# A change to a kernel

A Trainium2 kernel in Tile for eight cores. Each change is traced through the code before it is run; then its result is given, and at the end why.

## The inputs

From the reference program:

~~~python
kernel_name = 'mk_seq_postln_d1_jaxref_r4_2717a1'
~~~

The reference program's inputs, by name, type and shape, before any split over the cores:

~~~text
L0_attn_x: bfloat16 [16, 1024, 256]
L0_attn_Wq: bfloat16 [256, 256]
L0_attn_bq: bfloat16 [256]
L0_attn_Wk: bfloat16 [256, 256]
L0_attn_bk: bfloat16 [256]
L0_attn_Wv: bfloat16 [256, 256]
L0_attn_bv: bfloat16 [256]
L0_attn_Wo: bfloat16 [256, 256]
L0_attn_bo: bfloat16 [256]
L0_ffn_W1: bfloat16 [1024, 256]
L0_ffn_b1: bfloat16 [1024]
L0_ffn_W2: bfloat16 [256, 1024]
L0_ffn_b2: bfloat16 [256]
~~~

## The kernel

This version passes the check below.

~~~python
import math
import numpy as np
import ml_dtypes
import concourse.bass as bass
from concourse import mybir
BF = mybir.dt.bfloat16
F32 = mybir.dt.float32
AF = mybir.ActivationFunctionType
OP = mybir.AluOpType
AX = mybir.AxisListType
PSUM = bass.MemoryType.PSUM
B, S, D, H, HD, DFF = 2, 1024, 256, 16, 16, 1024
EPS_LN = 1e-5
EPS_Q = 1e-5
ALPHA = 1.5
VW = 32
RATE = 0.78
WARM = 0.95
LIM = 100
def input_shard_spec():
    return {"L0_attn_x": (("core_a", "core_b", "hbm"), None, None)}
def _tables():
    inv = 1.0 / 10000.0 ** (np.arange(0, HD, 2, dtype=np.float32) / HD)
    fr = np.outer(np.arange(S, dtype=np.float32), inv.astype(np.float32))
    cos, sin = np.cos(fr), np.sin(fr)
    j = (np.arange(128) % HD) // 2
    sign = np.where(np.arange(128) % 2 == 0, -1.0, 1.0)
    ct = cos[:, j].T.astype(np.float32)
    st = (sin[:, j].T * sign[:, None]).astype(np.float32)
    tab = np.stack([ct.reshape(128, 2, 512), st.reshape(128, 2, 512)], axis=2)
    return np.ascontiguousarray(tab.reshape(128, 2048))
def _selectors():
    p = np.arange(128)
    r = p % 32
    sel = np.zeros((128, 8 + 128), np.float32)
    for par in range(2):
        own = (r // 16) == par
        slot = r == (16 if par == 0 else 0)
        sel[:, par * 4 + 0] = own
        sel[:, par * 4 + 1] = slot
        sel[:, par * 4 + 2] = ~slot
        sel[:, par * 4 + 3] = slot
        for i in range(128):
            if own[i]:
                sel[i, 8 + (i // 32) * 32 + (16 if par == 0 else 0)] = -ALPHA / 256.0
    return sel
def kernel(tc, ins, outs):
    nc = tc.nc
    x_d = ins["L0_attn_x"]
    out_d = outs[0]
    bf = ml_dtypes.bfloat16
    idm_np = np.zeros((128, 256), np.float32)
    idm_np[:, 0:128] = np.eye(128)
    idm_np[np.arange(128) ^ 1, 128 + np.arange(128)] = 1.0
    idm_d = nc.inline_tensor(idm_np.astype(bf), name="c_idm")
    tab_d = nc.inline_tensor(_tables(), name="c_tab")
    sel_d = nc.inline_tensor(_selectors(), name="c_sel")
    cols = [0.0]
    def width(ap):
        n = 1
        for d in ap.shape[1:]:
            n *= d
        return n
    def mm(out, lhsT, rhs, **kw):
        cols[0] += width(out) * lhsT.shape[0] / 128
        return nc.tensor.matmul(out, lhsT, rhs, **kw)
    def tp(out, in_, ident):
        cols[0] += width(out)
        return nc.tensor.transpose(out, in_, ident)
    import contextlib
    es = contextlib.ExitStack()
    with es:
        const = es.enter_context(tc.tile_pool(name="const", bufs=1))
        big = es.enter_context(tc.tile_pool(name="big", bufs=1))
        work = es.enter_context(tc.tile_pool(name="work", bufs=2))
        ptp = es.enter_context(tc.tile_pool(name="ptp", bufs=3))
        small = es.enter_context(tc.tile_pool(name="small", bufs=4))
        ps_s = es.enter_context(tc.tile_pool(name="ps_s", bufs=1, space=PSUM))
        ps_o = es.enter_context(tc.tile_pool(name="ps_o", bufs=1, space=PSUM))
        ps_m = es.enter_context(tc.tile_pool(name="ps_m", bufs=2, space=PSUM))
        idm = const.tile([128, 2, 128], BF, name="idm")
        nc.scalar.dma_start(out=idm[:], in_=idm_d[:, :].rearrange("p (r e) -> p r e", r=2))
        ident, swap = idm[:, 0, :], idm[:, 1, :]
        wT = {nm: const.tile([128, 2, D], BF, name=f"wT_{nm}") for nm in ("q", "k", "v", "o")}
        xs = [[big.tile([128, 4, D], BF, name=f"xs{b}{n}") for n in range(2)] for b in range(B)]
        xT = [[big.tile([128, 2, 512], BF, name=f"xT{b}{n}") for n in range(2)] for b in range(B)]
        w1T = const.tile([128, 2, DFF], BF, name="w1T")
        w2T = const.tile([128, 8, D], BF, name="w2T")
        ffw = work.tile([128, 4, 2048], BF, name="ev", bufs=1)
        def load_w(nm):
            nc.sync.dma_start_transpose(out=wT[nm][:], in_=ins[f"L0_attn_W{nm}"][:, :])
        def load_x(b, n):
            nc.sync.dma_start_transpose(out=xT[b][n][:], in_=x_d[b, n * 512:(n + 1) * 512, :])
        tab = [const.tile([128, 2, 512], F32, name=f"tab{n}") for n in range(2)]
        bcol = const.tile([128, 3, 2], BF, name="bcol")
        sel = const.tile([128, 8 + 128], F32, name="sel")
        tab_v = tab_d[:, :].rearrange("p (n r s) -> p n r s", n=2, r=2)
        load_x(0, 0)
        load_w("k")
        load_w("q")
        nc.scalar.dma_start(out=sel[:], in_=sel_d[:, :])
        for hf in range(2):
            nc.scalar.dma_start(out=tab[0][:, :, hf * 256:(hf + 1) * 256], in_=tab_v[:, 0, :, hf * 256:(hf + 1) * 256])
        for i, nm in ((0, "q"), (1, "k")):
            nc.gpsimd.dma_start(out=bcol[:, i, :], in_=ins[f"L0_attn_b{nm}"][:].rearrange("(m p) -> p m", p=128))
        load_w("v")
        load_x(0, 1)
        nc.sync.dma_start(out=tab[1][:], in_=tab_v[:, 1])
        load_w("o")
        nc.sync.dma_start_transpose(out=ffw[:, 0, :].rearrange("p (c f) -> p c f", c=2), in_=ins["L0_ffn_W1"][:, :])
        nc.sync.dma_start_transpose(out=ffw[:, 1, :].rearrange("p (f d) -> p f d", f=8), in_=ins["L0_ffn_W2"][:, :])
        for n in range(2):
            load_x(1, n)
        for b in range(B):
            for n in range(2):
                nc.sync.dma_start(out=xs[b][n][:], in_=x_d[b, n * 512:(n + 1) * 512, :].rearrange("(t p) d -> p t d", p=128))
        zeros = work.tile([128, 512], BF, name="rope0")
        nc.vector.memset(zeros[:], 0.0)
        warm = const.tile([128, 1], F32, name="warm")
        nc.vector.memset(warm[:], 0.0)
        nc.scalar.preload_act_table_set("natural_log_exp_and_others")
        nc.scalar.activation(out=warm[:], in_=warm[:], func=AF.Exp)
        epsln = const.tile([128, 1], F32, name="epsln")
        nc.vector.memset(epsln[:], EPS_LN)
        ones_row = const.tile([1, 128], BF, name="ones_row")
        nc.gpsimd.memset(ones_row[:], 1.0)
        ones_sq = const.tile([128, 128], F32, name="ones_sq")
        nc.gpsimd.memset(ones_sq[:], 1.0)
        mhalf = const.tile([128, 2], F32, name="mhalf")
        nc.gpsimd.memset(mhalf[:], -0.5)
        V, kT, qT = [], [], []
        for b in range(B):
            v_ = [big.tile([128, 2, H, VW], BF, name=f"V{b}{t}") for t in range(4)]
            for t in v_:
                nc.gpsimd.memset(t[:, :, :, HD + 1:VW], 0.0)
                nc.gpsimd.memset(t[:, :, :, HD:HD + 1], 1.0)
            V.append(v_)
            kT.append([[big.tile([128, 512], BF, name=f"kT{b}{g}{n}") for n in range(2)] for g in range(4)])
            qT.append([[big.tile([128, 512], BF, name=f"qT{b}{g}{n}") for n in range(2)] for g in range(4)])
        nc.gpsimd.dma_start(out=bcol[:, 2, :], in_=ins["L0_attn_bv"][:].rearrange("(m p) -> p m", p=128))
        b1c = const.tile([128, 8], BF, name="b1c")
        nc.gpsimd.dma_start(out=b1c[:], in_=ins["L0_ffn_b1"][:].rearrange("(m p) -> p m", p=128))
        rows = const.tile([1, 2, D], BF, name="rows")
        nc.gpsimd.dma_start(out=rows[:, 0, :], in_=ins["L0_attn_bo"][:].rearrange("(o d) -> o d", o=1))
        nc.gpsimd.dma_start(out=rows[:, 1, :], in_=ins["L0_ffn_b2"][:].rearrange("(o d) -> o d", o=1))
        def msb():
            return ps_m.tile([128, 512], F32, name="ms")
        def msbf(shape):
            return ps_m.tile(shape, BF, name="ms")
        def scratch(dt=F32):
            k = turn[0] = (turn[0] + 1) % 4
            if k % 2:
                return ps_m.tile([128, 512 if dt is F32 else 1024], dt, name="ms")[:, 0:512]
            return ps_s.tile([128, 3 - k // 2, 512 if dt is F32 else 1024], dt, name=f"sc{k // 2}")[:, 0, 0:512]
        def scratch_sc(dt):
            turn[0] = 1 if turn[0] in (0, 3) else 3
            return scratch(dt)
        turn = [3]
        def heat(n, src=None):
            ps = ps_o.tile([128, 512], F32, name="acc")
            for _ in range(n):
                mm(ps[:], zeros[:, 0:128] if src is None else ident, zeros[:] if src is None else src, start=True, stop=True)
        bias2 = const.tile([128, 2, 2, 2], F32, name="bias2")
        def prep_bias():
            ps = msb()
            for r in range(2):
                mm(ps[:, r * 4:r * 4 + 4], idm[:, r, :], bcol[:, 0:2, :].rearrange("p i m -> p (i m)"), start=True, stop=True)
            nc.vector.tensor_copy(out=bias2[:].rearrange("p i r m -> p r i m"), in_=ps[:, 0:8].rearrange("p (r i m) -> p r i m", r=2, i=2))
        bvb = const.tile([128, 2, 128], BF, name="bvb")
        bo_bc = const.tile([128, D], F32, name="bo_bc")
        b2_bc = const.tile([128, D], F32, name="b2_bc")
        def prep_rows():
            for c in range(2):
                nc.gpsimd.tensor_copy(out=bvb[:, c, :], in_=bcol[:, 2, c:c + 1].to_broadcast([128, 128]))
            yield -2
            ps = msb()
            for c in range(2):
                mm(ps[:, 0:D], bvb[:, c, :], wT["o"][:, c, :], start=(c == 0), stop=False)
            mm(ps[:, 0:D], ones_row[:], rows[:, 0, :], start=False, stop=True)
            nc.vector.tensor_copy(out=bo_bc[:], in_=ps[:, 0:D])
            yield 1
            ps = msb()
            mm(ps[:, 0:D], ones_row[:], rows[:, 1, :], start=True, stop=True)
            nc.vector.tensor_copy(out=b2_bc[:], in_=ps[:, 0:D])
            yield 1
        comp = {}
        def stat(nm, m, r, c):
            return (wR if r else wT)[nm][:, c, m * 128:(m + 1) * 128]
        wR = {nm: const.tile([128, 2, D], BF, name=f"wR_{nm}") for nm in ("q", "k")}
        def prep_rot(nm, m, copy):
            dst, src = [t[:].rearrange("p c (m e t) -> p c m e t", m=2, t=2)[:, :, m] for t in (wR[nm], wT[nm])]
            for t in range(2):
                copy(out=dst[:, :, :, t], in_=src[:, :, :, 1 - t])
        def proj(b, nm, m, n, early=False):
            i = 0 if nm == "q" else 1
            cp = work.tile([128, 512], BF, name=f"cp_{nm}{m}{n}", bufs=1)
            comp[(b, nm, m, n)] = cp
            ab = []
            for r in range(2):
                ps = scratch() if early is True else msb()[:]
                for c in range(2):
                    mm(ps, stat(nm, m, r, c), xT[b][n][:, c, :], start=(c == 0), stop=(c == 1))
                t = work.tile([128, 512], F32, name=f"rope{r}")
                nc.vector.scalar_tensor_tensor(out=t[:], in0=ps, scalar=bias2[:, i, r, m:m + 1], in1=tab[n][:, r, :], op0=OP.add, op1=OP.mult)
                ab.append(t)
                if r == 0:
                    yield 1
            eng = nc.vector if early and nm == "q" else nc.gpsimd
            eng.tensor_tensor(out=cp[:], in0=ab[0][:], in1=ab[1][:], op=OP.add)
            yield 1
        def k_split(b, m, par, n, eng=None):
            (eng or nc.gpsimd).tensor_scalar(out=kT[b][m * 2 + par][n][:], in0=comp[(b, "k", m, n)][:], scalar1=sel[:, par * 4:par * 4 + 1], scalar2=sel[:, par * 4 + 1:par * 4 + 2], op0=OP.mult, op1=OP.add)
        wsel = {}
        def wsel_piece(b, m, early=False):
            ks = small.tile([128, 1], F32, name="ks")
            if early:
                junk = work.tile([128, 256], BF, name="aq1", bufs=1)
                nc.scalar.activation(out=junk[:], in_=comp[(b, "k", m, 0)][:, 0:256], func=AF.Abs, accum_out=ks[:])
            else:
                nc.vector.tensor_reduce(out=ks[:], in_=comp[(b, "k", m, 0)][:, 0:256], axis=AX.X, op=OP.add, apply_absolute_value=True)
            w = work.tile([128, 128], BF, name=f"wsel{m}", bufs=1)
            nc.vector.tensor_scalar(out=w[:], in0=sel[:, 8:136], scalar1=ks[:], scalar2=None, op0=OP.mult)
            wsel[(b, m)] = w
        absq = {}
        def abs_piece(b, m, n, early=False):
            aq = work.tile([128, 512], BF, name=f"aq{n}", bufs=1)
            cq = comp[(b, "q", m, n)]
            if early:
                nc.scalar.activation(out=aq[:], in_=cq[:], func=AF.Abs)
            else:
                nc.vector.tensor_scalar(out=aq[:].bitcast(mybir.dt.int16), in0=cq[:].bitcast(mybir.dt.int16), scalar1=0x7FFF, scalar2=None, op0=OP.bitwise_and)
            absq[(b, m, n)] = aq
        def q_split(b, m, n, pars=(0, 1)):
            ps = msb()[:]
            mm(ps, wsel[(b, m)][:], absq[(b, m, n)][:], start=True, stop=True)
            for par in pars:
                nc.vector.scalar_tensor_tensor(out=qT[b][m * 2 + par][n][:], in0=ps, scalar=sel[:, par * 4 + 3:par * 4 + 4], in1=comp[(b, "q", m, n)][:], op0=OP.mult, op1=OP.add)
        def v_piece(b, t2):
            ps = msb()
            for u in range(2):
                t = t2 * 2 + u
                for c in range(2):
                    mm(ps[:, u * D:(u + 1) * D], xT[b][t // 4][:, c, (t % 4) * 128:(t % 4 + 1) * 128], wT["v"][:, c, :], start=(c == 0), stop=(c == 1))
            nc.vector.tensor_copy(out=V[b][t2][:, :, :, 0:HD], in_=ps[:].rearrange("p (u h d) -> p u h d", u=2, d=HD))
        def quant(src, n, nm):
            s = small.tile([128, 2], F32, name="gs")
            flat = ffw[:, src, :]
            for hf in range(2):
                nc.vector.tensor_reduce(out=s[:, hf:hf + 1], in_=flat[:, hf * 1024:(hf + 1) * 1024], axis=AX.X, op=OP.add, apply_absolute_value=True)
                yield -1 - 2 * hf
            ps = msb()
            mm(ps[:, 0:2], ones_sq[:], s[:], start=True, stop=True)
            th = const.tile([128, 4], F32, name=f"th_{nm}")
            nc.vector.tensor_reduce(out=th[:, 2:3], in_=ps[:, 0:2], axis=AX.X, op=OP.add)
            nc.vector.tensor_scalar(out=th[:, 0:1], in0=th[:, 2:3], scalar1=0.5 / n, scalar2=0.5 * EPS_Q, op0=OP.mult, op1=OP.add)
            nc.vector.tensor_scalar(out=th[:, 1:2], in0=th[:, 0:1], scalar1=-1.0, scalar2=None, op0=OP.mult)
            yield -1
            neg = ffw[:, 2, :]
            qf = w2T[:].rearrange("p f d -> p (f d)") if src else w1T[:].rearrange("p c f -> p (c f)")
            nc.vector.tensor_scalar(out=neg, in0=flat, scalar1=th[:, 1:2], scalar2=None, op0=OP.is_lt)
            yield -1
            nc.vector.tensor_scalar(out=qf, in0=flat, scalar1=th[:, 0:1], scalar2=None, op0=OP.is_gt)
            yield -1
            nc.gpsimd.tensor_tensor(out=qf, in0=qf, in1=neg, op=OP.subtract)
            yield -1
        def late_prep():
            yield from prep_rows()
            yield from quant(0, 1024.0 * 256.0, "w1")
            yield from quant(1, 1024.0 * 256.0, "w2")
        chunks = [(0, 0, 512), (0, 512, 512), (1, 0, 256), (1, 256, 256), (1, 512, 128), (1, 640, 128), (1, 768, 128), (1, 896, 128)]
        steps, ends = [], []
        flow = []
        for ci, (b, q0, nq) in enumerate(chunks):
            flow += [(ci, g, kc, j) for g in range(4) for kc in range(8 * nq // 512) for j in range(4)]
            ends.append(len(flow))
        while sum(map(len, steps)) < len(flow):
            at = sum(map(len, steps))
            steps.append(flow[at:at + (2 if len(steps) % 2 else 3)])
        nsteps = len(steps)
        ends = [next(i for i in range(nsteps) if sum(map(len, steps[:i + 1])) >= e) for e in ends]
        rden = const.tile([128, B * S // 128 * H], F32, name="rden")
        rbase = [sum(c[2] for c in chunks[:ci]) // 128 * H for ci in range(len(chunks))]
        o_t, pts, acc = {}, {}, {}
        def scores(i, us=None):
            us = steps[i] if us is None else us
            ps = ps_s.tile([128, 3 - i % 2, 512], F32, name=f"sc{i % 2}")
            for kk in range(4):
                for a, (ci, g, kc, j) in enumerate(us):
                    b, q0, nq = chunks[ci]
                    kpu = 512 // nq
                    if kk >= kpu:
                        continue
                    kt = kc * kpu + kk
                    r = slice(32 * j, 32 * j + 32)
                    mm(
                        ps[:, a, kk * nq:(kk + 1) * nq], kT[b][g][kt // 4][r, (kt % 4) * 128:(kt % 4 + 1) * 128],
                        qT[b][g][q0 // 512][r, q0 % 512:q0 % 512 + nq], start=True, stop=True)
            pt = ptp.tile([128, 3 - i % 2, 512], BF, name=f"pt{i % 2}")
            nc.scalar.activation(out=pt[:, 0:len(us), :], in_=ps[:, 0:len(us), :], func=AF.Exp, scale=0.25)
            for a, u in enumerate(us):
                pts[u] = pt[:, a, :]
        def pv(u):
            ci, g, kc, j = u
            b, q0, nq = chunks[ci]
            kpu, nqt = 512 // nq, nq // 128
            pt = pts.pop(u)
            if kc == 0 and j == 0:
                acc[(ci, g)] = (ps_o.tile([128, nqt, 4, VW], F32, name="acc"), [])
            a, st = acc[(ci, g)]
            h = (g // 2) * 8 + 2 * j + g % 2
            for kk in range(kpu):
                kt = kc * kpu + kk
                for qt in range(nqt):
                    is_st = kt == 0 and j == 0 and qt == 0
                    col = kk * nq + qt * 128
                    ins_ = mm(
                        a[:, qt, j, :], pt[:, col:col + 128], V[b][kt // 2][:, kt % 2, h, :],
                        start=is_st, stop=(kt == 7 and j == 3 and qt == nqt - 1), skip_group_check=True)
                    if is_st:
                        st.append(ins_)
                    elif kt == 0:
                        tc.add_manual_dep(ins_.ins, st[0].ins.name, mybir.DependencyInfo(mybir.DependencyClass.NoSync, mybir.DependencyReason.DATA), reason="bank start")
            if kt == 7 and j == 3:
                if g == 0:
                    o_t[ci] = work.tile([128, nqt, D], BF, name="o_t")
                r0 = rbase[ci] + g * 4 * nqt
                r = rden[:, r0:r0 + 4 * nqt].rearrange("p (a c) -> p a c", c=4)
                nc.vector.reciprocal(out=r, in_=a[:, :, :, HD])
                ov = o_t[ci][:].rearrange("p q (m j e d) -> p q m j e d", m=2, j=4, e=2)[:, :, g // 2, :, g % 2, :]
                nc.vector.tensor_tensor(out=ov, in0=a[:, :, :, 0:HD], in1=r.unsqueeze(3).to_broadcast([128, nqt, 4, HD]), op=OP.mult)
        def rstd_of(mv, n):
            r = small.tile([128, 2], F32, name="rstd", bufs=4)
            nc.gpsimd.tensor_scalar(out=r[:, 0:n], in0=mv[:, 0:n, 1], scalar1=EPS_LN, scalar2=None, op0=OP.add)
            nc.gpsimd.tensor_tensor(out=r[:, 0:n], in0=r[:, 0:n], in1=mhalf[:, 0:n], op=OP.pow)
            return r
        def tail(ci):
            b, q0, nq = chunks[ci]
            nqt = nq // 128
            lag = 1 if nq == 128 else 2
            pairs = [list(range(a, min(a + 2, nqt))) for a in range(0, nqt, 2)]
            o = o_t[ci]
            x_ = xs[b][q0 // 512]
            xb = work.tile([128, nqt, D], F32, name=f"xb{ci % 2}", bufs=1)
            for qt in range(nqt):
                nc.gpsimd.tensor_tensor(out=xb[:, qt, :], in0=x_[:, q0 % 512 // 128 + qt, :], in1=bo_bc[:], op=OP.add)
            def transposed(src, nm):
                ps = msbf([128, 2, nq])
                for qt in range(nqt):
                    for c in range(2):
                        tp(ps[:, c, qt * 128:(qt + 1) * 128], src[:, qt, c * 128:(c + 1) * 128], ident)
                t = work.tile([128, 2, nq], BF, name=nm)
                nc.vector.tensor_copy(out=t[:], in_=ps[:])
                return t
            def norm(qts, t, mv, r, dst):
                for u, qt in enumerate(qts):
                    nc.vector.tensor_scalar(out=dst[:, qt, :], in0=t[:, u, :], scalar1=mv[:, u, 0:1], scalar2=r[:, u:u + 1], op0=OP.subtract, op1=OP.mult)
            def stats(ps, res, qts):
                n = len(qts)
                t = work.tile([128, 2, D], F32, name=f"t1{ci % 2}")
                nc.vector.tensor_tensor(out=t[:, 0:n, :], in0=ps[:, 0:n * D].rearrange("p (u d) -> p u d", u=n), in1=res[:, qts[0]:qts[0] + n, :], op=OP.add)
                mv = small.tile([128, 2, 2], F32, name="mv", bufs=4)
                for u in range(n):
                    bs = small.tile([128, 6], F32, name="bs")
                    nc.vector.bn_stats(out=bs[:], in_=t[:, u, :])
                    nc.vector.bn_aggr(out=mv[:, u, :], in_=bs[:])
                return t, mv, rstd_of(mv, n)
            oT = transposed(o, "oT")
            yield lag
            x1 = work.tile([128, nqt, D], BF, name="x1")
            xr = work.tile([128, nqt, D], F32, name=f"xb{ci % 2}", bufs=1)
            pend = []
            for qts in pairs:
                ps = msb()
                for u, qt in enumerate(qts):
                    for c in range(2):
                        mm(ps[:, u * D:(u + 1) * D], oT[:, c, qt * 128:(qt + 1) * 128], wT["o"][:, c, :], start=(c == 0), stop=(c == 1))
                pend.append((qts,) + stats(ps, xb, qts))
                yield 1 + (qts is pairs[-1])
            for qts, t, mv, r in pend:
                norm(qts, t, mv, r, x1)
                for qt in qts:
                    nc.gpsimd.tensor_tensor(out=xr[:, qt, :], in0=x1[:, qt, :], in1=b2_bc[:], op=OP.add)
                yield -lag if qts is pairs[-1] else -1
            x1T = transposed(x1, "x1T")
            yield lag
            hT = work.tile([128, 8, nq], BF, name=f"hT{ci % 2}", bufs=1)
            fpb = 512 // nq
            for f0 in range(0, 8, fpb):
                ps = msb()
                for f in range(f0, f0 + fpb):
                    o_ = (f - f0) * nq
                    for c in range(2):
                        mm(ps[:, o_:o_ + nq], w1T[:, c, f * 128:(f + 1) * 128], x1T[:, c, :], start=(c == 0), stop=(c == 1))
                for f in range(f0, f0 + fpb):
                    o_ = (f - f0) * nq
                    nc.vector.tensor_scalar(out=hT[:, f, :], in0=ps[:, o_:o_ + nq], scalar1=b1c[:, f:f + 1], scalar2=0.0, op0=OP.add, op1=OP.max)
                yield 1 + f0 // (8 - fpb)
            ob = work.tile([128, nqt, D], BF, name="ob")
            pend = []
            for qts in pairs:
                ps = msb()
                n = 0
                for u, qt in enumerate(qts):
                    for f in range(8):
                        mm(ps[:, u * D:(u + 1) * D], hT[:, f, qt * 128:(qt + 1) * 128], w2T[:, f, :], start=(f == 0), stop=(f == 7))
                        n += 1
                        if n % 4 == 0 and n < 8 * len(qts):
                            yield 1
                pend.append((qts,) + stats(ps, xr, qts))
                yield 1 + (qts is pairs[-1])
            for qts, t, mv, r in pend:
                norm(qts, t, mv, r, ob)
            if ci == len(chunks) - 2:
                held.append(ob)
            else:
                send(ci, ob)
            yield -1
        held = []
        def last_tail(ci):
            b, q0, nq = chunks[ci]
            n, c0 = q0 // 512, q0 % 512
            ps1 = msb()[:, 0:D]
            for c in range(2):
                mm(ps1, bvb[:, c, :], wT["o"][:, c, :], start=(c == 0), stop=False, skip_group_check=True)
            mm(ps1, ones_row[:], rows[:, 0, :], start=False, stop=False, skip_group_check=True)
            for c in range(2):
                mm(ps1[:, c * 128:(c + 1) * 128], xT[b][n][:, c, c0:c0 + 128], ident, start=False, stop=False, skip_group_check=True)
            yield 0
            def transposed(src, nm):
                ps = scratch_sc(BF)
                for c in range(2):
                    tp(ps[:, c * 128:(c + 1) * 128], src[:, 0, c * 128:(c + 1) * 128], ident)
                t = work.tile([128, 2, 128], BF, name=nm)
                nc.vector.tensor_copy(out=t[:].rearrange("p c q -> p (c q)"), in_=ps[:, 0:256])
                return t
            def stats(ps):
                bs = small.tile([128, 6], F32, name="bs")
                nc.vector.bn_stats(out=bs[:], in_=ps)
                mv = small.tile([128, 2], F32, name="mv", bufs=4)
                nc.vector.bn_aggr(out=mv[:], in_=bs[:])
                r = small.tile([128, 2], F32, name="rstd", bufs=4)
                nc.scalar.activation(out=r[:, 0:1], in_=mv[:, 1:2], func=AF.Ln, bias=epsln[:])
                nc.scalar.activation(out=r[:, 1:2], in_=r[:, 0:1], func=AF.Exp, scale=-0.5)
                return mv, r
            def norm(ps, mr, dst):
                nc.vector.tensor_scalar(out=dst, in0=ps, scalar1=mr[0][:, 0:1], scalar2=mr[1][:, 1:2], op0=OP.subtract, op1=OP.mult)
            oT = transposed(o_t[ci], "oT")
            for c in range(2):
                mm(ps1, oT[:, c, :], wT["o"][:, c, :], start=False, stop=(c == 1), skip_group_check=True)
            check(1, rbase[-2], B * S // 128 * H)
            bad = work.tile([128, 32], BF, name="wsel1", bufs=1)
            ball = work.tile([128, 8, 32], BF, name="wsel0", bufs=1)
            nc.vector.tensor_scalar(out=bad[:], in0=okay[:, 1:2].to_broadcast([128, 32]), scalar1=okay[:, 0:1], scalar2=0.5, op0=OP.mult, op1=OP.is_lt)
            x1 = work.tile([128, 1, D], BF, name="x1")
            mr = stats(ps1)
            yield 1
            norm(ps1, mr, x1[:, 0, :])
            while not held:
                more()
            send(ci - 1, held[0], (bad, ball))
            heat(1, w1T[:, 0, 0:512])
            x1T = transposed(x1, "x1T")
            yield 0
            hT = work.tile([128, 8, nq], BF, name=f"hT{ci % 2}", bufs=1)
            for k in range(4):
                ps = scratch()
                for u in range(2):
                    f = k * 2 + u
                    for c in range(2):
                        mm(ps[:, u * 128:(u + 1) * 128], w1T[:, c, f * 128:(f + 1) * 128], x1T[:, c, :], start=(c == 0), stop=(c == 1))
                for u in range(2):
                    f = k * 2 + u
                    if k % 2:
                        nc.scalar.activation(out=hT[:, f, :], in_=ps[:, u * 128:(u + 1) * 128], func=AF.Relu, bias=b1c[:, f:f + 1])
                    else:
                        nc.vector.tensor_scalar(out=hT[:, f, :], in0=ps[:, u * 128:(u + 1) * 128], scalar1=b1c[:, f:f + 1], scalar2=0.0, op0=OP.add, op1=OP.max)
            ob = work.tile([128, 1, D], BF, name="ob")
            bank = ps_o.tile([128, 512], F32, name="acc")
            ps2 = bank[:, 0:D]
            mm(ps2, ones_row[:], rows[:, 1, :], start=True, stop=False, skip_group_check=True)
            for c in range(2):
                mm(ps2[:, c * 128:(c + 1) * 128], x1T[:, c, :], ident, start=False, stop=False, skip_group_check=True)
            for f in range(8):
                mm(ps2, hT[:, f, :], w2T[:, f, :], start=False, stop=(f == 7), skip_group_check=True)
            mr = stats(ps2)
            worst = small.tile([128, 1], F32, name="ks")
            nc.vector.tensor_reduce(out=worst[:], in_=ball[:], axis=AX.XY, op=OP.max)
            norm(ps2, mr, ob[:, 0, :])
            ps = scratch_sc(F32)
            mm(ps[:, 0:1], ones_sq[:], worst[:], start=True, stop=True)
            nc.vector.tensor_scalar(out=flag[:], in0=ps[:, 0:1], scalar1=0.5, scalar2=None, op0=OP.is_ge)
            send(ci, ob)
        def send(ci, ob, extra=None):
            b, q0, nq = chunks[ci]
            nqt = nq // 128
            ev = work.tile([128, 8, nqt, D], BF, name="ev" if nq > 128 else "evs", bufs=1 if nq > 128 else 2)
            outs_ = [ev[:]] + ([extra[1][:]] if extra else [])
            with tc.collective(replica_groups=[list(range(8))], shared_outs=outs_, sems=1) as cc:
                (recv,) = cc.sems
                cc.remote_dma_broadcast_einops(ev[:].rearrange("p r t d -> p r (t d)"), ob[:].rearrange("p t d -> p (t d)"), remote_sem=recv, repeat="R p f -> S p R f")
                if extra:
                    cc.remote_dma_broadcast_einops(extra[1][:], extra[0][:], remote_sem=recv, repeat="R p f -> S p R f")
                cc.wait_inc(recv, 16 * len(outs_), acquire=outs_)
            dst = out_d[:, :, :].rearrange("(r b) s d -> b r s d", b=2)[b][:, q0:q0 + nq, :].rearrange("r (t p) d -> p r t d", p=128)
            last = ci == len(chunks) - 1
            if nqt == 1:
                for hf in range(2):
                    (nc.scalar if last and hf else nc.sync).dma_start(out=dst[:, hf * 4:(hf + 1) * 4, 0, :], in_=ev[:, hf * 4:(hf + 1) * 4, 0, :])
            else:
                for r in range(8):
                    nc.sync.dma_start(out=dst[:, r], in_=ev[:, r, :, :])
        def drain(gen):
            for _ in gen:
                pass
        es.enter_context(tc.manual_schedule(engines={mybir.EngineType.PE, mybir.EngineType.Activation, mybir.EngineType.DVE}))
        heat(8)
        prep_bias()
        prep_rot("k", 0, nc.vector.tensor_copy)
        prep_rot("q", 0, nc.scalar.copy)
        for nm in ("k", "q"):
            prep_rot(nm, 1, nc.gpsimd.tensor_copy)
        def rope_part(nm, lo, hi, banks):
            i = 0 if nm == "q" else 1
            if (0, nm, 0, 0) not in comp:
                comp[(0, nm, 0, 0)] = work.tile([128, 512], BF, name=f"cp_{nm}00", bufs=1)
            ab = []
            for r in range(2):
                ps = banks()[:, 0:hi - lo]
                for c in range(2):
                    mm(ps, stat(nm, 0, r, c), xT[0][0][:, c, lo:hi], start=(c == 0), stop=(c == 1))
                t = work.tile([128, 512], F32, name=f"rope{r}")
                nc.vector.scalar_tensor_tensor(out=t[:, 0:hi - lo], in0=ps, scalar=bias2[:, i, r, 0:1], in1=tab[0][:, r, lo:hi], op0=OP.add, op1=OP.mult)
                ab.append(t[:, 0:hi - lo])
            nc.vector.tensor_tensor(out=comp[(0, nm, 0, 0)][:, lo:hi], in0=ab[0], in1=ab[1], op=OP.add)
        def k_part(lo, hi):
            nc.scalar.activation(out=kT[0][0][0][:, lo:hi], in_=comp[(0, "k", 0, 0)][:, lo:hi], func=AF.Identity, scale=sel[:, 0:1], bias=sel[:, 1:2])
        def shift_part(lo, hi):
            ps = scratch()[:, 0:hi - lo]
            mm(ps, wsel[(0, 0)][:], absq[(0, 0, 0)][:, lo:hi], start=True, stop=True)
            nc.vector.scalar_tensor_tensor(out=qT[0][0][0][:, lo:hi], in0=ps, scalar=sel[:, 3:4], in1=comp[(0, "q", 0, 0)][:, lo:hi], op0=OP.mult, op1=OP.add)
        absq[(0, 0, 0)] = work.tile([128, 512], BF, name="aq0", bufs=1)
        def abs_part(lo, hi):
            nc.scalar.activation(out=absq[(0, 0, 0)][:, lo:hi], in_=comp[(0, "q", 0, 0)][:, lo:hi], func=AF.Abs)
        rope_part("k", 0, 256, scratch)
        heat(1)
        rope_part("q", 0, 256, scratch)
        heat(1)
        wsel_piece(0, 0, early=True)
        abs_part(0, 256)
        rope_part("q", 256, 512, scratch)
        heat(2)
        shift_part(0, 256)
        k_part(0, 256)
        abs_part(256, 512)
        heat(2)
        shift_part(256, 512)
        spare = [ps_s.tile([128, 2, 512], F32, name="sc1")[:, 0, :], msb()]
        rope_part("k", 256, 512, lambda: spare.pop(0))
        def rest0():
            b = 0
            k_part(256, 512)
            v_piece(b, 0)
            yield 1
            yield from proj(b, "k", 0, 1, early=2)
            v_piece(b, 1)
            yield 1
            k_split(b, 0, 0, 1, nc.vector)
            v_piece(b, 2)
            yield 1
            k_split(b, 0, 1, 0)
            q_split(b, 0, 0, pars=(1,))
            k_split(b, 0, 1, 1)
            yield 1
            v_piece(b, 3)
            yield 1
            yield from proj(b, "k", 1, 0)
            yield from proj(b, "q", 1, 0)
            wsel_piece(b, 1)
            yield from proj(b, "k", 1, 1)
            abs_piece(b, 1, 0)
            k_split(b, 1, 0, 0)
            k_split(b, 1, 1, 0)
            yield 2
            q_split(b, 1, 0)
            k_split(b, 1, 0, 1)
            k_split(b, 1, 1, 1)
            yield 1
            yield from proj(b, "q", 0, 1)
            yield from proj(b, "q", 1, 1)
            abs_piece(b, 0, 1)
            yield 1
            q_split(b, 0, 1)
            abs_piece(b, 1, 1)
            yield 1
            q_split(b, 1, 1)
            yield 1
        def batch(b):
            for m in range(2):
                yield from proj(b, "k", m, 0)
                yield from proj(b, "k", m, 1)
                wsel_piece(b, m)
                yield from proj(b, "q", m, 0)
                k_split(b, m, 0, 0)
                k_split(b, m, 1, 0)
                yield from proj(b, "q", m, 1)
                k_split(b, m, 0, 1)
                k_split(b, m, 1, 1)
                abs_piece(b, m, 0)
                if m == 0:
                    for t2 in range(2):
                        v_piece(b, t2)
                        yield 1
                abs_piece(b, m, 1)
                if m == 0:
                    for t2 in range(2):
                        v_piece(b, t2 + 2)
                        yield 1
                else:
                    yield 2
                for n in range(2):
                    q_split(b, m, n)
                    yield 2
        okay = const.tile([128, 2], F32, name="okay")
        flag = const.tile([128, 1], mybir.dt.int32, name="flag")
        def check(part, lo, hi):
            a = work.tile([128, B * S // 128 * H], F32, name="cp_k00", bufs=1)
            nc.vector.tensor_scalar(out=a[:, lo:hi], in0=rden[:, lo:hi], scalar1=2.0 ** -LIM, scalar2=None, op0=OP.is_ge)
            nc.vector.scalar_tensor_tensor(out=a[:, lo:hi], in0=rden[:, lo:hi], scalar=2.0 ** LIM, in1=a[:, lo:hi], op0=OP.is_le, op1=OP.mult)
            nc.vector.tensor_reduce(out=okay[:, part:part + 1], in_=a[:, lo:hi], axis=AX.X, op=OP.min)
        def guard_early():
            check(0, 0, rbase[-2])
            yield 1
        def exact_shift(b, m, par, n):
            g = m * 2 + par
            mask = sel[:, par * 4 + 2:par * 4 + 3]
            slot = 16 if par == 0 else 0
            qz = work.tile([128, 512], BF, name="cp_q00", bufs=1)
            nc.vector.tensor_scalar(out=qz[:], in0=qT[b][g][n][:], scalar1=mask, scalar2=None, op0=OP.mult)
            mx = work.tile([128, 4, 4], F32, name="cp_q01", bufs=1)
            for qt in range(4):
                for j in range(4):
                    ps = ps_s.tile([128, 2, 512], F32, name="sc1")
                    r = slice(32 * j, 32 * j + 32)
                    for kn in range(2):
                        mm(ps[:, kn, :], qz[r, qt * 128:(qt + 1) * 128], kT[b][g][kn][r, :], start=True, stop=True)
                    nc.vector.tensor_reduce(out=mx[:, qt, j:j + 1], in_=ps[:], axis=AX.XY, op=OP.max)
            spread = work.tile([128, 4, 4, 32], BF, name="cp_k01", bufs=1)
            nc.vector.memset(spread[:], 0.0)
            nc.vector.tensor_scalar(out=spread[:, :, :, slot], in0=mx[:], scalar1=-1.0, scalar2=None, op0=OP.mult)
            ps = msbf([128, 512])
            for qt in range(4):
                tp(ps[:, qt * 128:(qt + 1) * 128], spread[:, qt, :, :].rearrange("p j r -> p (j r)"), ident)
            nc.vector.scalar_tensor_tensor(out=qT[b][g][n][:], in0=qT[b][g][n][:], scalar=mask, in1=ps[:], op0=OP.mult, op1=OP.add)
        def replay():
            for b in range(B):
                for m in range(2):
                    for par in range(2):
                        for n in range(2):
                            exact_shift(b, m, par, n)
            acc.clear()
            for ci in range(len(chunks)):
                us = [u for u in flow if u[0] == ci]
                for i in range(0, len(us), 2):
                    scores(1, us[i:i + 2])
                    for u in us[i:i + 2]:
                        pv(u)
                drain(tail(ci))
        todo = [(0, rest0), (0, late_prep), (0, lambda: batch(1))]
        todo += [(ends[c] + (3 if chunks[c][2] > 128 else 2), lambda c=c: tail(c)) for c in range(len(chunks) - 1)]
        todo.insert(-1, (ends[-3] + 6, guard_early))
        active = []
        credit, need = [0.0], [0.0]
        ctab = xT[0][0][:, 0, :]
        def fill(i):
            while len(active) < 2 and todo and todo[0][0] <= i:
                active.append([todo.pop(0)[1](), 0])
            credit[0] = min(credit[0] + (1.0 if i < 24 or i >= ends[2] else RATE), 2.0)
            if credit[0] < 1.0:
                return
            for ent in list(active):
                if ent[1] > i:
                    continue
                try:
                    lag = next(ent[0])
                    ent[1] = i + abs(lag)
                    if lag < 0:
                        if i >= ends[-2]:
                            continue
                        return
                    credit[0] -= 1.0
                    return
                except StopIteration:
                    active.remove(ent)
        def idle(i):
            need[0] = max(need[0] + (904 if i % 2 else 1331) * WARM - cols[0], -600.0)
            cols[0] = 0.0
            n = int(need[0] / 448 + 0.5) if need[0] > (600 if i % 2 else 200) else 0
            need[0] -= n * 448
            for _ in range(n):
                nc.tensor.matmul(msb()[:, 0:448], ident, ctab[:, 0:448], start=True, stop=True)
        queue, done = [], []
        scores(0)
        for i in range(nsteps):
            if i + 1 < nsteps:
                scores(i + 1)
            if i > 0:
                queue += [(i - 1, u) for u in steps[i - 1]]
                while queue:
                    at, u = queue[0]
                    if u[2] == 0 and u[3] == 0 and i < at + 3 and any(v[1] != u[1] or v[0] != u[0] for _, v in done[-1:]):
                        break
                    queue.pop(0)
                    done.append((at, u))
                    pv(u)
            if i < nsteps - 1:
                fill(i)
            idle(i)
        def more():
            while todo or active:
                if not active:
                    active.append([todo.pop(0)[1](), 0])
                try:
                    next(active[0][0])
                    return
                except StopIteration:
                    active.pop(0)
            heat(1, w1T[:, 0, 0:512])
        end = last_tail(len(chunks) - 1)
        next(end)
        for u in [u for _, u in queue] + steps[-1]:
            pv(u)
        while True:
            try:
                for _ in range(next(end)):
                    more()
            except StopIteration:
                break
        with tc.If(nc.values_load(flag[0:1, 0:1], min_val=0, max_val=1) > 0):
            replay()
~~~

## The check

Each version is built for the chip and then run in the instruction-level simulator with its race detector on. The run must end, and the outputs must be finite and agree with the reference within bounds. A version can fail by a data race, a semaphore race, a deadlock, NaN or inf, wrong values, a read of memory that it has not written, or a refusal by the build. The simulator fills memory that was never written with NaN and refuses most reads of bytes that still belong to an earlier tile. Tile gives a tile its slot at its first write; tiles of one tag take their slots in the order in which the code first writes them, while other ready work may be reordered; a deadlock over slots is found when the kernel is built.

## Change 1, to the kernel above

~~~diff
--- before.py
+++ after.py
@@ -16,6 +16,8 @@
 VW = 32
 RATE = 0.78
 WARM = 0.95
+MARGIN = 100
+FORCE = 2.5
 LIM = 100
 def input_shard_spec():
     return {"L0_attn_x": (("core_a", "core_b", "hbm"), None, None)}
@@ -55,17 +57,20 @@
     idm_d = nc.inline_tensor(idm_np.astype(bf), name="c_idm")
     tab_d = nc.inline_tensor(_tables(), name="c_tab")
     sel_d = nc.inline_tensor(_selectors(), name="c_sel")
-    cols = [0.0]
+    cols, spent, late = [0.0], [0.0], [0.0]
     def width(ap):
         n = 1
         for d in ap.shape[1:]:
             n *= d
         return n
     def mm(out, lhsT, rhs, **kw):
-        cols[0] += width(out) * lhsT.shape[0] / 128
+        w = width(out)
+        cols[0] += w * lhsT.shape[0] / 128
+        spent[0] += (0 if lhsT.shape[0] == 32 else 27 if w <= 32 else max(w / 1.95, 105))
         return nc.tensor.matmul(out, lhsT, rhs, **kw)
     def tp(out, in_, ident):
         cols[0] += width(out)
+        spent[0] += width(out) / 1.95
         return nc.tensor.transpose(out, in_, ident)
     import contextlib
     es = contextlib.ExitStack()
@@ -674,8 +679,9 @@
         def fill(i):
             while len(active) < 2 and todo and todo[0][0] <= i:
                 active.append([todo.pop(0)[1](), 0])
-            credit[0] = min(credit[0] + (1.0 if i < 24 or i >= ends[2] else RATE), 2.0)
-            if credit[0] < 1.0:
+            credit[0] = min(credit[0] + (1.0 if i < 24 or i >= ends[2] else RATE), 3.0)
+            room = (1331 if i % 2 else 904) - 372 - MARGIN
+            if credit[0] < 1.0 or (credit[0] < FORCE and late[0] + 372 + spent[0] + 530 - (904 if i % 2 else 1331) > room):
                 return
             for ent in list(active):
                 if ent[1] > i:
@@ -715,6 +721,8 @@
             if i < nsteps - 1:
                 fill(i)
             idle(i)
+            late[0] = max(late[0] + 372 + spent[0] - (904 if i % 2 else 1331), 0.0)
+            spent[0] = 0.0
         def more():
             while todo or active:
                 if not active:
~~~

### Trace

1. Hunks in order.
   - Hunk 1 adds the constants `MARGIN = 100` and `FORCE = 2.5`.
   - Hunk 2 adds the Python lists `spent` and `late`. `mm` and `tp` add an estimated PE time to `spent[0]`. The emitted instructions keep their operands.
   - Hunk 3, in `fill`, raises the credit cap from 2.0 to 3.0 and adds a second reason to return without advancing any generator.
   - Hunk 4 updates `late[0]` and clears `spent[0]` at the end of each loop trip.
   - No tile, bank, tag or semaphore is edited. What moves is the program position of everything emitted by `rest0`, `late_prep`, `batch` and `tail`.

2. Hunk 2, legality. `w = width(out)` is the same product as before, and `lhsT.shape[0]` was already read. `spent` is defined before `mm`, and `fill` and the loop are in the same function as `late`. `heat`, `scores` and `pv` all go through `mm`; only `idle` calls `nc.tensor.matmul` directly and adds nothing. No name is missing, so the build meets no Python error here.

3. What does `spent[0]` hold when `fill(0)` is reached? It starts at 0.0 and its only reset is `spent[0] = 0.0` at the end of a loop trip, so the whole prologue counts.
   - `heat(8)`: 8 matmuls of width 512, each 512/1.95 = 262.6, sum about 2100.
   - `prep_bias`: two of width 4, 27 each, 54.
   - Four `rope_part` calls, four matmuls each of width 256 (131.3): about 2100.
   - `heat(1)`, `heat(1)`, `heat(2)`, `heat(2)`: 6 × 262.6, about 1575.
   - Two `shift_part`: about 263.
   - `scores(0)` and `scores(1)` have `lhsT.shape[0] == 32`, so 0.
   
   The total is about 6090.

4. `fill(0)` by hand. `credit[0] = min(0 + 1.0, 3.0) = 1.0`. For i = 0, `room = 904 - 372 - 100 = 432`. The test is `credit[0] < FORCE and late[0] + 372 + spent[0] + 530 - 1331 > room`, that is 1.0 < 2.5 and about 0 + 372 + 6090 + 530 − 1331 = 5661 > 432. Both hold, so `fill(0)` returns. `rest0()` has been placed in `active`, but a generator body does not run until `next`, so none of its lines are emitted. In the old code credit 1.0 was not below 1.0 and `next` ran here.

5. End of trip 0: `late[0] = max(0 + 372 + 6090 - 1331, 0)`, about 5131, and `spent[0]` becomes 0.

6. Trip 1. `scores(2)` is emitted, then `queue` receives the three units of `steps[0]`: (0,0,0,0), (0,0,0,1), (0,0,0,2). For the first, `u[2] == 0 and u[3] == 0` holds and `i < at + 3` holds, but `done[-1:]` is empty, so `any(...)` is False and there is no break. Hence `pv((0,0,0,0))` is emitted at i = 1. It takes `kt = 0`, so its moving operand is `V[0][0][:, 0, h, :]`, 32 columns.

7. Who writes those bytes before this point? The `nc.gpsimd.memset` lines write columns `HD + 1:VW` and `HD:HD + 1`, that is 16 to 31. Columns 0 to 15 are written only by `nc.vector.tensor_copy(out=V[b][t2][:, :, :, 0:HD], ...)` in `v_piece(b, 0)`. That call stands in the first segment of `rest0`, after `k_part(256, 512)`, and `batch(1)` writes only `V[1]`. By step 4 it has not been emitted.

   Could ordering rescue it? Dependencies are drawn from traced order, and PE and DVE are under `tc.manual_schedule`. A write traced later than the read becomes a write after it; it cannot feed the read. So the matmul reads 16 columns per head that nothing has written.

8. `fill(1)`: credit 2.0, still below 2.5. `room = 1331 - 472 = 859`. `spent[0]` holds 3 units × 4 matmuls × 27 = 324. The sum is 5131 + 372 + 324 + 530 − 904, about 5453 > 859. It returns again.

9. Trip 2 emits `scores(3)` first. `steps` has 3, 2, 3, 2 units, so `steps[3]` holds flow units 8 and 9, kc = 2. It reads `kT[0][0][0][r, 256:384]`. The prologue wrote only `k_part(0, 256)`; `k_part(256, 512)` is in the unrun first segment of `rest0`. A second unwritten read follows. `fill(2)` then has credit 3.0 ≥ 2.5 and finally runs that segment, two trips late.

10. A later trip. Forced each trip from here (2.0 + 1.0 = 3.0 again), `rest0` stays two trips behind. `k_split(b, 0, 0, 1, nc.vector)` is in its fifth segment, formerly at `fill(4)`, now at `fill(6)`. `scores(6)` is emitted in trip 5 with units 15 to 17, and unit 16 has kc = 4, so it reads `kT[0][0][1]`, a tile with no write at all before it. How the builder treats a read of a tile with no first write is not in the printed lines; if it objects at trace time, the cause is the same missing write.

11. Does the higher cap do harm by itself? After a force one credit is spent and one is gained, so at rate 1.0 the lag does not grow past two trips. The cap alone only lets delayed work catch up, and `active` still gives one segment per call. This place closes; the harm comes from the two skipped calls.

12. Is a data race created? The late `v_piece` write and the early `pv` read touch the same bytes, but Tile tracks write-after-read on tiles and puts a wait between them. PSUM use follows pool tags as before. No unordered pair appears.

13. Weighing. `fill(0)` and `fill(1)` return on every schedule, because the decision is plain Python arithmetic with a margin of thousands. The first fault met is the read of `V[0][0]` columns 0 to 15 by the first `pv`, followed by unwritten `kT[0][0][0]` columns from 256 and the never-written `kT[0][0][1]`. The NaN fill would carry into the accumulators and outputs, as a consequence of that read. The forecast is a failure by reading memory never written, with NaN as the next most likely label.

Verdict before the run: it reads memory that it has not written, or goes out of bounds (chance of passing: 2 in 100).

### Result

The version read memory that it had not written, or went out of bounds.

~~~text
concourse.bass_interp.WorkerFailure: Worker process crashed during simulation: 1 (exit code 1), 2 (exit code 1), 3 (exit code 1), 4 (exit code 1), 5 (exit code 1), 6 (exit code 1), 7 (exit code 1), 8 (exit code 1)
Worker 1 raised RuntimeError: Attempt to read data for sbuf tensor V00_173 (id: 32) accessed memory that's partially uninitialized
(The other workers' errors are in this exception's `raised`, and on stderr.)
~~~

## Trying a fix

Steps 4 and 7 found it: `V00_173` is `V[0][0]`, whose columns 0 to 15 lack `v_piece(b, 0)` because the `FORCE` test stops `fill(0)`. The repair is to keep `rest0` on every trip, since step 10's `k_split` at `fill(4)` has no slack.

~~~diff
--- before.py
+++ after.py
@@ -682,5 +682,5 @@
             credit[0] = min(credit[0] + (1.0 if i < 24 or i >= ends[2] else RATE), 3.0)
             room = (1331 if i % 2 else 904) - 372 - MARGIN
-            if credit[0] < 1.0 or (credit[0] < FORCE and late[0] + 372 + spent[0] + 530 - (904 if i % 2 else 1331) > room):
+            if credit[0] < 1.0 or (i >= 24 and credit[0] < FORCE and late[0] + 372 + spent[0] + 530 - (904 if i % 2 else 1331) > room):
                 return
             for ent in list(active):
~~~

Through i = 23 the old placement returns, and `rest0` ends there. Afterwards the budget test can hold work only until credit 2.5. `batch(1)` is first read at trip 101 and should finish its first half near trip 60. The main remaining risk is a late tail or `guard_early`: it becomes due at 185 and must run by `fill(203)`. At rate 1.0 only a few trips can be lost, so a pass is likely. Chance of passing: 87 in 100.

The patched version passed the check.

The run met no unwritten read in the simulator; the patched version was not run on a chip. The patch cures the fault and gives up the budget test before `i = 24`; the prologue's estimate still enters `late[0]`. Corrections: "on every trip": `rest0` skips trip 14 after its only `yield 2`. "due at 185": `ends[-3]` is 178, so 184.

## Why change 1 failed

The deciding rule is that Tile draws dependencies in emission order: a write emitted after a read waits for that read and never feeds it. Before the change, only a credit below 1.0 could make `fill` return on trip 0 before stepping a generator; credit was 1.0 there, so `v_piece(b, 0)` always came before the first `pv`.

A chip would be harmed: the matmul would take whatever bytes lay in those columns. The `rden` check looks only at denominators, so it need not trigger `replay`.

The trace in hindsight. Steps 4, 6 and 7 decided it and hold.

Step 11 is false in "`active` still gives one segment per call": once `i >= ends[-2]`, a negative lag takes `continue`, so both entries of `active` can be stepped in one call. The verdict did not rest on it. Step 1's list of what moves is short: `guard_early` is also stepped by `fill`, and the number of matmuls that `idle` emits follows `cols`. Step 13's NaN did not travel to the outputs, since the simulator stopped at the read.

Step 10 left open how the builder treats a read of `kT[0][0][1]` emitted before that tile's first write (`k_split` writes it later, so step 13's "never-written" is too strong); the run reached simulation, so the build did not refuse it. The second unwritten read, `kT[0][0][0]` columns 256 to 383 in step 9, is absent from the patched version, where `fill(0)` runs `k_part(256, 512)` before `scores(3)`.

To carry over. When emission of producers is throttled by a running cost estimate, evaluate the gate on the first trips with everything the counter gathered before the loop. Then check that each fixed-position consumer still comes after its writer.
